# A change to a kernel

A Trainium2 kernel in raw Bass. Each change is traced through the code before it is run; then its result is given, and at the end why.

## The inputs

The reference program's inputs, by name, type and shape:

~~~text
x: float32 [50000, 256]
src: int32 [12500]
dst: int32 [12500]
edge_attr_64: float32 [12500, 64]
edge_weight: float32 [12500]
node_type_100: int32 [50000]
L0_gnn_W_qkv: float32 [768, 256]
L0_gnn_b_qkv: float32 [768]
L0_gnn_W_ff: float32 [256, 256]
L0_gnn_b_ff: float32 [256]
L1_gnn_embed_table: float32 [100, 256]
L1_gnn_W_dist: float32 [64, 256]
L1_gnn_b_dist: float32 [256]
L1_gnn_W_comb: float32 [512, 256]
L1_gnn_b_comb: float32 [256]
~~~

## The kernel

This version passes the check below. Parts that the changes do not touch are left out, as marked.

~~~python
from contextlib import ExitStack
import concourse.bass as bass
from concourse import mybir
import numpy as np
P = 128
ALU = mybir.AluOpType
ACT = mybir.ActivationFunctionType
AX = mybir.AxisListType
F32 = mybir.dt.float32
BF16 = mybir.dt.bfloat16
I32 = mybir.dt.int32
F32R = mybir.dt.float32r
EPS = 1e-5
FAR = 1.0e30
# ... lines 15 to 19 left out
def build(nc, x, src, dst, attr, weight, ntype, w_qkv, b_qkv, w_ff, b_ff, table, w_dist, b_dist, w_comb, b_comb, out):
    N, D = x.shape
    E, RBF = attr.shape
    SPECIES = table.shape[0]
    DC = D // P
    HD = 32
    HPC = P // HD
    SCALE = float(1.0 / np.sqrt(HD))
# ... lines 28 to 35 left out
    EB = 2 * P
    B = -(-E // EB)
    T = 2 * B
    FULL_T, REST_E = divmod(E, P)
    TL = 7
    NCH = T // TL
    CH = TL * P
    H8 = D // HD
    RC = NCH * H8
    assert NCH * TL == T and RC <= P
# ... lines 46 to 48 left out
    assert T == FULL_T + 1 and B % 2 == 1 and T <= P
    LEAD = 9
    AFTER = LEAD + B
    ctx = ExitStack()
    def sb(name, shape, dt=F32):
        return ctx.enter_context(nc.sbuf_tensor(name, shape, dt))
    def sem(name):
        return ctx.enter_context(nc.semaphore(name))
    def sems(name):
        return [sem(f"{name}{i}") for i in range(2)]
    ps = ctx.enter_context(nc.psum_tensor("ps", [P, 8, 512], F32))
    def bank(k):
        return ps[:, k, :].rearrange("p (c n) -> p c n", c=2)
# ... lines 62 to 91 left out
    idx = sb("idx", [P, B, 6], I32)
    src_i = sb("src_i", [P, T], I32)
    cut = sb("cut", [P, B, 2])
# ... lines 95 to 102 left out
    att = sb("att", [P, T * H8])
# ... lines 104 to 120 left out
    on = sb("on", [P, SLOTS, ROWS * D])
    flags = sb("flags", [RC, 3])
    row4 = sb("row4", [1, 3, RC])
    thr, far = (sb(n, [1, 4, RC]) for n in ("thr", "far"))
    lr = sb("lr", [1, 2, RC + 2])
    cr = sb("cr", [1, 2, RC])
    carry = sb("carry", [RC, 2, 2])
    dch = sb("dch", [RC, CH + 2], I32)
    dcf = sb("dcf", [RC, CH + 2])
# ... lines 130 to 132 left out
    sorting = ExitStack()
    def so(name, shape, dt=F32):
        return sorting.enter_context(nc.sbuf_tensor(name, shape, dt))
    pairs_i = so("pairs_i", [T, 2, P], I32)
    pairs_gt = so("pairs_gt", [T, P])
    descents = so("descents", [T, 1])
    dst_chunk = so("dst_chunk", [P, CHUNK], I32)
    place, less, tied, early_tied = (so(n, [P, CHUNK]) for n in ("place", "less", "tied", "early_tied"))
    s_dst, s_src, edge_i, rank_i = (so(n, [P, T], I32) for n in ("s_dst", "s_src", "edge_i", "rank_i"))
    s_wgt, dst_f, edge_f, rank = (so(n, [P, T]) for n in ("s_wgt", "dst_f", "edge_f", "rank"))
    part = so("part", [P, 1])
    m_rank, m_src, m_dst = (so(n, [P, 1], I32) for n in ("m_rank", "m_src", "m_dst"))
    m_wgt = so("m_wgt", [P, 1])
    m_attr = so("m_attr", [P, RBF])
    sorting.close()
    softmax = ExitStack()
    def sx(name, shape, dt=F32):
        return softmax.enter_context(nc.sbuf_tensor(name, shape, dt))
# ... lines 151 to 157 stand in the diff
        return last_pass.enter_context(nc.sbuf_tensor(name, shape, dt))
    atc = lp("atc", [P, 2, RBF + 1])
    atT = lp("atT", [RBF + 1, EB])
    hot = lp("hot", [P, EB], F32R)
    off = lp("off", [P, EB])
    emb = lp("emb", [P, 2, EB])
    ev, num, zeT = (lp(n, [P, 2, 2, EB]) for n in ("ev", "num", "zeT"))
    agg = lp("agg", [P, 3, 2, EB])
    est = lp("est", [P, 2, 6])
    emv = lp("emv", [P, 2, 2])
    esd1, er1, ess, esd2, er2 = (lp(n, [P, 2]) for n in ("esd1", "er1", "ess", "esd2", "er2"))
    t2 = lp("t2", [P, 2, D])
    ye, oe = (lp(n, [P, 2, 2, D]) for n in ("ye", "oe"))
    ejunk = lp("ejunk", [P, 2, D])
    last_pass.close()
    xs, xd = (sb(n, [P, 2, 2, D]) for n in ("xs", "xd"))
    xs_hi, xs_lo, xd_hi, xd_lo = (sb(n, [P, 2, EB], F32R) for n in ("xs_hi", "xs_lo", "xd_hi", "xd_lo"))
    ze_hi, ze_lo = (z_hi[:, :, c, :].rearrange("p a (c n) -> p a c n", c=2) for c in range(DC))
    num_hi, num_lo = (z_lo[:, :, c, :].rearrange("p a (c n) -> p a c n", c=2) for c in range(DC))
    xdT, vT = (sb(n, [P, 2, 2, EB]) for n in ("xdT", "vT"))
# ... lines 178 to 252 left out
    e_xdc = sem("receiver_rows_copied")
# ... lines 254 to 258 left out
    e_kp = sem("k_product")
    e_vp = sem("v_product")
    e_q = sem("q_copied")
    e_v = sem("v_ready")
    e_prod = sem("qk_ready")
    e_att = sem("scores_ready")
    e_xdo = sems("receiver_rows_stored")
    e_vo = sems("values_stored")
    c_pad = sem("chunk_pads_set")
    c_dst = sem("chunk_receivers_landed")
    c_flt = sem("chunk_receivers_float")
    c_mask = sem("chunk_masks_ready")
    c_neg = sem("chunk_offsets_ready")
    c_same = sem("same_receiver_stored")
    c_att = sem("chunk_scores_transposed")
    c_step = sem("chunk_steps_done")
    STEPS = ("flag0", "flag1", "flags", "running_maximum", "chunk_maximum", "flag_rows", "link0", "link1", "link2", "links", "far_links",
             "maximum_rows", "scan0", "maximum_scans", "shift0", "maximum_carries", "maximum_columns", "maximum0", "maximum", "difference",
# ... lines 277 to 282 stand in the diff
    c_out = sem("attention_stored")
    l_ev = sems("values_and_attention_landed")
    l_x = sems("receiver_columns_landed")
    l_s = sems("same_receiver_landed")
    e_tb = sems("types_landed")
    e_at = sems("attributes_landed")
    e_sc = sems("scatter_landed")
    e_ev = sem("weighted_values_ready")
    e_num = sem("attention_sums_ready")
    e_atc = sem("attributes_scaled")
    e_atp = sem("attributes_transposed")
    e_atT = sem("attributes_copied")
    e_hot = sem("onehot_ready")
    e_off = sem("squared_type_distances")
    e_embp = sem("embedding_product")
    e_emb = sem("embedding_copied")
    e_wdp = sem("filter_product")
    e_msg = sem("messages_ready")
# ... lines 301 to 325 left out
    xd_o = nc.dram_tensor("xd_o", [B, P, 2 * EB], F32).ap()
    v_o = nc.dram_tensor("v_o", [B, P, 2 * EB], F32).ap()
    a_o = nc.dram_tensor("a_o", [H8, T * P], F32).ap()
# ... lines 329 to 334 left out
    attr_blocks = attr_o[0:(B - 1) * EB, :].rearrange("(b t p) r -> b p t r", t=2, p=P)
    ntype_rows = ntype.rearrange("(n a) -> n a", a=1)
    def inside(g):
        return 0 <= g < G
    def size(g):
        return (REST_P, REST_J) if g == G - 1 else (P, ROWS)
    def half(g, j):
        return 2 + (2 * g + j // 2) % 3
    def relaxed(g):
        return g < LEAD or g >= AFTER
    def split(g):
        return 3 if not relaxed(g + 1) else 2 if g < AFTER + B // 2 else 1
    def within(b):
        return 0 <= b < B
    def in_parts(g):
        return within(g - LEAD)
    def lows(g):
        return DC * min(max(g - LEAD, 0), B)
    def flat(a):
        return a.rearrange("p c n -> p (c n)")
# ... lines 355 to 360 stand in the diff
            sp.dma_start(wc[:], w_comb.rearrange("(c p) n -> p c n", p=P)).then_inc(s_w1, 16)
            sp.dma_start(bc[:], b_comb.rearrange("(a n) -> a n", a=1).to_broadcast([P, D])).then_inc(s_w1, 16)
            sp.dma_start(bff_row[:], b_ff.rearrange("(a n) -> a n", a=1).to_broadcast([P, D])).then_inc(s_w1, 16)
            sp.dma_start(bff_col[:], b_ff.rearrange("(c p) -> p c", p=P)).then_inc(s_w1, 16)
            sp.dma_start(xin[:, 0, :], x_steps[0]).then_inc(n_x[0], 16)
            sp.wait_ge(s_pad, 1)
            for k, a in enumerate((dst, dst[1:E])):
                n = a.shape[0]
                full = n // P
                sp.dma_start(pairs_i[0:full, k, :], a[0:full * P].rearrange("(t p) -> t p", p=P)).then_inc(o_rows, 16)
                sp.dma_start(pairs_i[full:full + 1, k, 0:n - full * P],
                             a[full * P:n].rearrange("(t p) -> t p", t=1)).then_inc(o_rows, 16)
            for g in range(1, SLOTS):
                sp.dma_start(xin[:, g, :], x_steps[g]).then_inc(n_x[g], 16)
            for to, a in ((src_o, src), (dst_o, dst), (weight_o, weight)):
                sp.dma_start(to.rearrange("(a n) -> a n", n=CHUNK // 2), a.rearrange("(a n) -> a n", n=CHUNK // 2)).then_inc(o_copied, 16)
        def load(g):
# ... lines 378 to 410 left out
        def row(a, lo, hi):
            return a[lo:hi].rearrange("(a n) -> a n", a=1)
        def chunk_load(t):
            if t == 0:
                sp.wait_ge(c_pad, 2)
                sp.dma_start(dch[0:H8, 1:CH + 2], row(dst_o, 0, CH + 1).to_broadcast([H8, CH + 1])).then_inc(c_dst, 16)
            elif t < NCH - 1:
                sp.dma_start(dch[H8 * t:H8 * (t + 1), :], row(dst_o, CH * t - 1, CH * (t + 1) + 1).to_broadcast([H8, CH + 2])).then_inc(c_dst, 16)
            else:
                n = E - (NCH - 1) * CH + 1
                sp.dma_start(dch[RC - H8:RC, 0:n], row(dst_o, E - n, E).to_broadcast([H8, n])).then_inc(c_dst, 16)
        def keep_values(b):
            par = b % 2
            sp.wait_ge(e_v, 2 * (b + 1))
            sp.dma_start(v_o[b], flat(vT[:, par])).then_inc(e_vo[par], 16)
        def keep_receivers(b):
            par = b % 2
            sp.wait_ge(e_xdc, b + 1)
            sp.dma_start(xd_o[b], flat(xdT[:, par])).then_inc(e_xdo[par], 16)
        def same_store(t):
            sp.wait_ge(c_mask, 1)
            sp.dma_start(row(same_o, CH * t, CH * (t + 1)), same_c[H8 * t:H8 * t + 1, :]).then_inc(c_same, 16)
# ... lines 433 to 437 left out
        def attribute_load(n):
            par = n % 2
            after(sp, e_atc, 3 * (n - 1))
            if n == B - 1:
# ... lines 442 to 449 left out
        def attention_load(n):
            par = n % 2
            after(sp, e_ev, n - 1)
            for q in range(HPC):
                sp.dma_start(abc[q * HD:(q + 1) * HD, par],
                             a_o[q:H8:HPC, EB * n:EB * (n + 1)].rearrange("(a c) n -> a c n", a=1).to_broadcast([HD, DC, EB])).then_inc(l_ev[par], 16)
# ... lines 456 to 465 left out
        for g in range(G):
# ... lines 467 to 484 left out
            if g == AFTER + 2 or g == AFTER + 3:
                for t in range(NCH // 2):
                    same_store(t + (g - AFTER - 2) * (NCH // 2))
            if g == AFTER + 27:
                sp.wait_ge(c_step, step["attention"])
                sp.dma_start(a_o.rearrange("h (t j) -> t h j", t=NCH), a_c[:]).then_inc(c_out, 16)
            if g == AFTER + 28:
                for par in range(2):
                    n = len(range(par, B, 2))
                    sp.wait_ge(e_xdo[par], 16 * n)
                    sp.wait_ge(e_vo[par], 16 * n)
                sp.wait_ge(c_same, 16 * NCH)
                sp.wait_ge(o_attr, 16)
            if g == AFTER + 29 or g == AFTER + 30:
                value_load(g - AFTER - 29)
                same_load(g - AFTER - 29)
            if g == AFTER + 31 or g == AFTER + 32:
                receiver_load(g - AFTER - 31)
                attribute_load(g - AFTER - 31)
            if g == AFTER + 34:
                sp.wait_ge(s_tyc, 1)
                sp.dma_start(type_rows.rearrange("(t p) -> t p", p=P), ty_rows[:]).then_inc(s_tys, 16)
            if g == AFTER + 36:
# ... lines 508 to 510 left out
            if g == AFTER + 37 or g == AFTER + 38:
                sp.wait_ge(c_out, 16)
                attention_load(g - AFTER - 37)
        for g in range(G - 3, G):
            store(g)
        for i in range(-1, B):
            if 2 <= i + 1 < B:
                same_load(i + 1)
            if 2 <= i + 2 < B:
                value_load(i + 2)
                attention_load(i + 2)
            if 2 <= i + 3 < B:
                attribute_load(i + 3)
            if 2 <= i < B:
                receiver_load(i)
            if 2 <= i + 3 < B:
# ... lines 527 to 530 left out
    def _(pool):
# ... lines 532 to 541 left out
        pool.memset(dch[:, 0:CH + 1], -7).then_inc(c_pad, 1)
        pool.memset(dch[:, CH + 1:CH + 2], -9).then_inc(c_pad, 1)
# ... lines 544 to 558 left out
        def z_add(g):
# ... lines 560 to 566 left out
            pool.tensor_tensor(z, xx, bb, ALU.add).then_inc(n_z, 1)
# ... lines 568 to 594 left out
        def final(g):
# ... lines 596 to 601 left out
            scale = r2[0:np_, q, split(g):nj].rearrange("p (j a) -> p j a", a=1).to_broadcast([np_, n, D])
            pool.tensor_tensor(rows[0], rows[1], scale, ALU.mult).then_inc(n_od, 1)
# ... lines 604 to 615 left out
        def weigh(n):
# ... lines 617 to 619 left out
            pool.tensor_tensor(ev[:, par], abc[:, par], v2[:, par], ALU.mult).then_inc(e_ev, 1)
        def edge_z_low(n):
# ... lines 622 to 624 left out
            pool.tensor_tensor(flat(ze_lo[:, n % 2]), flat(zeT[:, n % 2]), flat(ze_hi[:, n % 2]), ALU.subtract).then_inc(e_zl, 1)
        def sum_low(n):
# ... lines 627 to 629 left out
            pool.tensor_tensor(flat(num_lo[:, n % 2]), flat(num[:, n % 2]), flat(num_hi[:, n % 2]), ALU.subtract).then_inc(e_nl, 1)
# ... lines 631 to 637 left out
        for g in range(G):
# ... lines 639 to 644 left out
            if within(b):
                type_gather(b)
                if b % 2 == 1:
                    type_gather(B + b // 2)
            if B + B // 2 + g - AFTER in range(B + B // 2, T):
                type_gather(B + B // 2 + g - AFTER)
# ... lines 651 to 658 left out
            if g == AFTER + 1:
                pool.wait_ge(c_mask, 1)
                pool.tensor_scalar(neg_a[:], same_c[:], FAR, -FAR, ALU.mult, ALU.add).then_inc(c_neg, 1)
            if g == AFTER + 2:
                pool.wait_ge(c_mask, 2)
                pool.tensor_scalar(neg_b[:], next_c[:], FAR, -FAR, ALU.mult, ALU.add).then_inc(c_neg, 1)
            if g == AFTER + 5:
                pool.wait_ge(c_mask, 3)
                pool.wait_ge(c_step, step["running_maximum"])
                pool.tensor_scalar(neg_a[:], first_c[:], FAR, -FAR, ALU.mult, ALU.add).then_inc(c_neg, 1)
            if g == AFTER + 6:
                pool.wait_ge(c_mask, 4)
                pool.wait_ge(c_step, step["chunk_maximum"])
                pool.tensor_scalar(neg_b[:], last_c[:], FAR, -FAR, ALU.mult, ALU.add).then_inc(c_neg, 1)
            if g == AFTER + 26:
# ... lines 674 to 677 left out
        pool.wait_ge(c_step, step["attention"])
        pool.wait_ge(c_out, 16)
        pool.wait_ge(c_same, 16 * NCH)
        for i in range(-1, B + 5):
# ... lines 682 to 692 left out
        for par in range(2):
            pool.wait_ge(e_sc[par], 32 * len(range(par, B, 2)))
    @block.tensor
    def _(pe):
        mm = pe.matmul
        pe.wait_ge(s_id, 1)
        def x_transposes(g):
# ... lines 700 to 702 left out
            for c in range(DC):
# ... lines 704 to 706 left out
                for j in range(nj):
                    last = pe.transpose(ps[:, c, j * P:j * P + np_], xin[0:np_, q, j * D + c * P:j * D + (c + 1) * P], ident[0:np_, 0:np_])
                last.then_inc(n_tp, 1)
        def z_product(g, h):
# ... lines 711 to 713 left out
            if in_parts(g):
                pe.wait_ge(s_mix, 4)
                pe.wait_ge(n_zl, lows(g + 1))
                for j in range(2 * h, 2 * h + 2):
                    to = ps[:, half(g, j), (j % 2) * D:(j % 2 + 1) * D]
                    for k in range(DC):
                        hi, lo = (a[:, g % 2, k, j * P:(j + 1) * P] for a in (z_hi, z_lo))
                        mm(to, hi, mix_hi[:, k, :], start=k == 0, stop=False)
                        mm(to, hi, mix_lo[:, k, :], start=False, stop=False)
                        last = mm(to, lo, mix_hi[:, k, :], start=False, stop=k == DC - 1)
                last.then_inc(n_y, 1)
                return
            for j in range(2 * h, min(2 * h + 2, nj)):
                for k in range(DC):
                    last = mm(ps[0:np_, half(g, j), (j % 2) * D:(j % 2 + 1) * D],
                              zT[:, g % 2, k, j * P:j * P + np_], w_mix[:, k, :], start=k == 0, stop=k == DC - 1)
            last.then_inc(n_y, 1)
        def edge_columns():
            pe.wait_ge(o_flag, 1)
            pe.wait_ge(s_ef, 1)
            for k in range(4):
                last = pe.transpose(ps[:, C, k * T:(k + 1) * T], rows_f[:, k, :], ident[0:T, 0:T])
            last.then_inc(s_ep, 1)
        def weight_transposes(k):
# ... lines 738 to 740 left out
            for r in range(4 * DC):
                pe.transpose(ps[:, A + r // 4, (r % 4) * P:(r % 4 + 1) * P], w_raw[:, r, k * P:(k + 1) * P], ident[:]).then_inc(s_wtp, 1)
# ... lines 743 to 755 left out
        def edge_product(to, hi, lo, o, bias):
            for t in range(2):
# ... lines 758 to 760 left out
                for k in range(DC):
                    mm(to[:, t, :], hi[:, k, e:e + P], w_hi[:, k, o:o + D], start=k == 0 and not bias, stop=False)
                    mm(to[:, t, :], hi[:, k, e:e + P], w_lo[:, k, o:o + D], start=False, stop=False)
                    last = mm(to[:, t, :], lo[:, k, e:e + P], w_hi[:, k, o:o + D], start=False, stop=k == DC - 1)
            return last
        def q_product(b):
# ... lines 767 to 769 left out
            edge_product(bank(C), xd_hi, xd_lo, 0, False).then_inc(e_qp, 1)
        def k_product(b):
            pe.wait_ge(e_xsh, b + 1)
            pe.wait_ge(e_xsl, b + 1)
            pe.wait_ge(e_xdc, b + 1)
            edge_product(bank(A), xs_hi, xs_lo, D, True).then_inc(e_kp, 1)
        def v_product(b):
            to = bank(A + 1)
            for c in range(2):
                o = 2 * D + c * P
                for k in range(DC):
                    mm(to[:, c, :], w_hi[:, k, o:o + P], xs_hi[:, k, :], start=k == 0, stop=False)
                    mm(to[:, c, :], w_hi[:, k, o:o + P], xs_lo[:, k, :], start=False, stop=False)
                    last = mm(to[:, c, :], w_lo[:, k, o:o + P], xs_hi[:, k, :], start=False, stop=k == DC - 1)
            last.then_inc(e_vp, 1)
        def score_chunks():
            pe.wait_ge(e_att, B)
            pe.wait_ge(e_prod, B)
            pe.wait_ge(e_v, 2 * B)
            for g in range(TL):
# ... lines 790 to 801 stand in the diff
        def carry_columns(n):
            pe.wait_ge(c_step, step["sum_carries" if n else "maximum_carries"])
            for k in range(2):
                last = mm(ps[0:RC, C, 3 * P + k:3 * P + k + 1], cr[0:1, k, :], one_col[0:1, :], start=True, stop=True)
# ... lines 806 to 812 stand in the diff
            par = n % 2
            pe.wait_ge(e_nh, n + 1)
            pe.wait_ge(e_nl, n + 1)
            after(pe, e_z, 2 * (n - 1))
            for c in range(2):
                to = bank(FF[par])[:, c, :]
                for k in range(DC):
                    hi, lo = (w[:, k, c * P:(c + 1) * P] for w in (wff_hi, wff_lo))
                    mm(to, hi, num_hi[:, par, k, :], start=k == 0, stop=False)
                    mm(to, hi, num_lo[:, par, k, :], start=False, stop=False)
                    last = mm(to, lo, num_hi[:, par, k, :], start=False, stop=k == DC - 1)
            last.then_inc(e_ffp, 1)
        def z_rows(n):
            par = n % 2
            pe.wait_ge(e_z, 2 * (n + 1))
            after(pe, e_st, n)
            for t in range(2):
                for c in range(DC):
# ... lines 831 to 839 left out
        def mix(n):
# ... lines 841 to 843 left out
            for t in range(2):
                for k in range(DC):
                    hi, lo = (a[:, n % 2, k, t * P:(t + 1) * P] for a in (ze_hi, ze_lo))
                    mm(bank(MIX)[:, t, :], hi, mix_hi[:, k, :], start=k == 0, stop=False)
                    mm(bank(MIX)[:, t, :], hi, mix_lo[:, k, :], start=False, stop=False)
                    last = mm(bank(MIX)[:, t, :], lo, mix_hi[:, k, :], start=False, stop=k == DC - 1)
# ... lines 850 to 854 left out
        def attribute_columns(n):
            pe.wait_ge(e_atc, 3 * (n + 1))
            after(pe, e_atT, n)
            for t in range(2):
                last = pe.transpose(ps[0:RBF + 1, AT, t * P:(t + 1) * P], atc[:, t, :], ident[:])
# ... lines 860 to 876 left out
        for k in range(DC):
            last = mm(ps[:, 3, 0:D], ones_mean[:], wc[:, k, :], start=k == 0, stop=k == DC - 1)
# ... lines 879 to 881 left out
        mm(ps[0:1, C, 0:1], descents[:], one_col[0:T, :], start=True, stop=True).then_inc(o_sum, 1)
        pe.wait_ge(s_wready, 2)
        for g in range(G):
# ... lines 885 to 903 left out
            if g == AFTER + 1:
                score_chunks()
            if g == AFTER + 4:
                chunk_ends(0)
            if g == AFTER + 7:
                chunk_ends(1)
            if g == AFTER + 9:
                carry_columns(0)
            if g == AFTER + 16:
                chunk_ends(2)
            if g == AFTER + 18:
                carry_columns(1)
            if g == AFTER + 33:
# ... lines 917 to 922 left out
        for i in range(-1, B + 2):
# ... lines 924 to 940 left out
    def _(act):
        def zT_copy(g):
            for c in range(DC):
# ... lines 944 to 946 left out
                act.activation(to[:, g % 2, c, :], ps[:, c, :], ACT.Identity, bias=bff_col[:, c:c + 1]).then_inc(n_tc, 1)
# ... lines 948 to 953 left out
        def squares(g, h):
# ... lines 955 to 958 left out
            for j in range(2 * h, min(2 * h + 2, nj)):
                last = act.activation(junk[0:np_, j, :], yn[0:np_, q, j * D:(j + 1) * D], ACT.Square,
                                      scale=float(D ** -0.5), accum_out=ss[0:np_, q, j:j + 1])
# ... lines 962 to 968 left out
        def final(g):
# ... lines 970 to 973 left out
            for j in range(split(g)):
                last = act.activation(on[0:np_, q, j * D:(j + 1) * D], yn[0:np_, q, j * D:(j + 1) * D], ACT.Copy,
                                      scale=r2[0:np_, q, j:j + 1])
            last.then_inc(n_oa, 1)
        def weight_copies(k):
            act.wait_ge(s_wtp, 8 * k + 4)
            act.activation(w_hi[:, k, 0:2 * D], ps[:, A, :], ACT.Copy).then_inc(s_wtc, 1)
            act.wait_ge(s_wtp, 8 * k + 8)
            act.activation(w_hi[:, k, 2 * D:3 * D], ps[:, A + 1, 0:D], ACT.Copy).then_inc(s_wtc, 1)
            act.activation(wff_hi[:, k, :], ps[:, A + 1, D:2 * D], ACT.Copy).then_inc(s_wtc, 1)
        def bias_copies():
            act.wait_ge(s_w, 16 * 7)
            act.activation(b_raw[:, 2, :], bc[:], ACT.Copy).then_inc(s_blow, 1)
            act.wait_ge(s_blow, 1)
            act.activation(b_rows[0:1], b_raw[0:1], ACT.Copy).then_inc(s_brow, 1)
            act.activation(b_hi[HD:HD + 1], b_raw[HD:HD + 1], ACT.Copy).then_inc(s_blow, 1)
        def parts(n):
# ... lines 991 to 993 left out
            act.activation(flat(xd_hi), ps[:, A, :], ACT.Copy).then_inc(e_xdh, 1)
            after(act, e_xdo[par], 16 * (n // 2))
            act.activation(flat(xdT[:, par]), ps[:, A, :], ACT.Copy).then_inc(e_xdc, 1)
            act.wait_ge(e_xsp, n + 1)
            after(act, e_vp, n)
            act.activation(flat(xs_hi), ps[:, A + 1, :], ACT.Copy).then_inc(e_xsh, 1)
        def v_copy(b):
            par = b % 2
            act.wait_ge(e_vp, b + 1)
            after(act, e_vo[par], 16 * (b // 2))
            for c in range(2):
                act.activation(vT[:, par, c, :], bank(A + 1)[:, c, :], ACT.Identity, bias=bqkv[:, 4 + c:5 + c]).then_inc(e_v, 1)
        def scaled(n):
            par = n % 2
            act.wait_ge(e_at[par], 16 * (n // 2 + (2 if n == B - 1 else 1)))
            after(act, e_atp, n)
            for t in range(2):
                act.activation(atc[:, t, 0:RBF], at[:, par, t, :], ACT.Copy, scale=cut[:, n, t:t + 1]).then_inc(e_atc, 1)
            act.activation(atc[:, :, RBF], cut[:, n, 0:2], ACT.Copy).then_inc(e_atc, 1)
        def attribute_copy(n):
            act.wait_ge(e_atp, n + 1)
            after(act, e_wdp, n)
            act.activation(atT[:], ps[0:RBF + 1, 5, 0:EB], ACT.Copy).then_inc(e_atT, 1)
        def onehot(n):
# ... lines 1018 to 1022 left out
            act.activation(hot[0:SPECIES, :], off[0:SPECIES, :], ACT.Relu, bias=one_col[0:SPECIES, :], scale=-1.0).then_inc(e_hot, 1)
        def embedding_copy(n):
            act.wait_ge(e_embp, n + 1)
            after(act, e_msg, n)
            act.activation(flat(emb), ps[:, 6, :], ACT.Copy).then_inc(e_emb, 1)
# ... lines 1028 to 1031 left out
        def edge_z_high(n):
            act.wait_ge(e_z, 2 * (n + 1))
            after(act, e_mixp, n - 1)
            act.activation(flat(ze_hi[:, n % 2]), flat(zeT[:, n % 2]), ACT.Copy).then_inc(e_zh, 1)
        def sum_high(n):
            act.wait_ge(e_num, 2 * (n + 1))
            after(act, e_ffp, n - 1)
            act.activation(flat(num_hi[:, n % 2]), flat(num[:, n % 2]), ACT.Copy).then_inc(e_nh, 1)
        def agg_term(n):
            act.wait_ge(e_aggp, n + 1)
            after(act, e_y, 2 * n)
            act.activation(flat(t2), ps[:, 4, :], ACT.Copy).then_inc(e_t2, 1)
        def edge_squares(n):
# ... lines 1045 to 1047 left out
            for t in range(2):
                last = act.activation(ejunk[:, t, :], ye[:, par, t, :], ACT.Square, scale=float(D ** -0.5), accum_out=ess[:, t:t + 1])
# ... lines 1050 to 1053 left out
        def edge_final(n):
# ... lines 1055 to 1057 left out
            for t in range(2):
                act.activation(oe[:, par, t, :], ye[:, par, t, :], ACT.Copy, scale=er2[:, t:t + 1]).then_inc(e_oe, 1)
# ... lines 1060 to 1064 left out
        for g in range(G):
# ... lines 1066 to 1073 left out
                zT_copy(g + 1)
            if g == 4:
                act.wait_ge(s_echain, 7)
                act.activation(ct[:, 3, :], ct[:, 2, :], ACT.Sin, bias=half_pi[:], scale=-float(np.pi) / CUTOFF).then_inc(s_sin, 1)
            if inside(g - 1):
                squares(g - 1, 1)
                std2(g - 1)
            if not relaxed(g):
                zT_copy(g + 1)
            if inside(g - 2):
                final(g - 2)
            if g == 5:
                bias_copies()
            if g == 6 or g == 7:
                weight_copies(g - 6)
            if g == 3:
                act.wait_ge(s_wready, 2)
                for k in range(DC):
# ... lines 1092 to 1099 stand in the diff
                act.activation(ty_rows[:], ps[0:T, A, 0:P], ACT.Copy).then_inc(s_tyc, 1)
        squares(G - 1, 0)
        final(G - 2)
        squares(G - 1, 1)
        std2(G - 1)
        final(G - 1)
        act.wait_ge(c_out, 16)
        act.wait_ge(c_same, 16 * NCH)
        scaled(0)
        onehot(0)
        for i in range(-1, B + 4):
            if within(i - 2):
                edge_z_high(i - 2)
            if within(i + 1):
                attribute_copy(i + 1)
            if within(i + 2):
                scaled(i + 2)
            if within(i):
# ... lines 1118 to 1131 left out
    def _(dve):
# ... lines 1133 to 1140 left out
        for c in range(DC):
            dve.tensor_tensor(wc[:, c, c * P:(c + 1) * P], wc[:, c, c * P:(c + 1) * P], ident[:], ALU.add).then_inc(s_wchain, 1)
        dve.wait_ge(s_wchain, 2)
        dve.tensor_reduce(wc_mean[:], wc[:], AX.X, ALU.add).then_inc(s_wsum, 1)
        dve.tensor_reduce(bc_mean[:], bc[:], AX.X, ALU.add).then_inc(s_wsum, 1)
        dve.wait_ge(s_wsum, 2)
        dve.tensor_scalar(wc_mean[:], wc_mean[:], 1.0 / D, None, ALU.mult).then_inc(s_wsum, 1)
        dve.tensor_scalar(bc_mean[:], bc_mean[:], 1.0 / D, None, ALU.mult).then_inc(s_wsum, 1)
        dve.wait_ge(s_wsum, 4)
        for c in range(2 * DC):
            dve.tensor_scalar(wc[:, c, :], wc[:, c, :], wc_mean[:, c:c + 1], None, ALU.subtract).then_inc(s_wchain, 1)
        dve.tensor_scalar(bc[:], bc[:], bc_mean[:], None, ALU.subtract).then_inc(s_wchain, 1)
        dve.wait_ge(s_wchain, 7)
        dve.wait_ge(s_cm, 1)
        for c in range(DC):
            dve.tensor_tensor(w_mix[:, c, :], wc[:, c, :], ps[:, 3, 0:D], ALU.subtract).then_inc(s_wready, 1)
# ... lines 1157 to 1159 left out
        dve.tensor_reduce(descents[:], pairs_gt[:], AX.X, ALU.add).then_inc(o_desc, 1)
        dve.wait_ge(o_sum, 1)
        dve.tensor_copy(unsorted[:], ps[0:1, 7, 0:1]).then_inc(o_flag, 1)
        dve.wait_ge(o_flag, 1)
        def compare(c, t):
# ... lines 1165 to 1170 left out
            dve.scalar_tensor_tensor(out=early_tied[:], in0=place[:], scalar=e, in1=tied[:], op0=ALU.is_lt, op1=ALU.mult).then_inc(q_step, 1)
            dve.wait_ge(q_step, n + 3)
            own(dve, s_dve_passed)
            dve.tensor_tensor(less[:], less[:], early_tied[:], ALU.add).then_inc(q_step, 1)
            dve.wait_ge(q_step, n + 4)
            own(dve, s_dve_passed)
            dve.tensor_reduce(part[:], less[:], AX.X, ALU.add).then_inc(q_part, 1)
            dve.wait_ge(q_part, c * T + t + 1)
            own(dve, s_dve_passed)
            dve.tensor_tensor(r, r, part[:], ALU.add).then_inc(q_step, 1)
            dve.wait_ge(q_step, n + 5)
            own(dve, s_dve_passed)
        with dve.If(dve.value_load(unsorted[0:1, 0:1], min_val=0, max_val=E) > 1):
# ... lines 1184 to 1190 left out
            with dve.Fori(0, CHUNKS) as c:
# ... lines 1192 to 1195 left out
                dve.tensor_scalar(edge_f[:], edge_f[:], -float(CHUNK), None, ALU.add).then_inc(q_shift, 1)
# ... lines 1197 to 1205 left out
        def edge_cutoffs():
            dve.wait_ge(s_ep, 1)
            dve.tensor_copy(cols[:].rearrange("p k t -> p (k t)"), ps[:, 7, 0:4 * T]).then_inc(s_ec, 1)
            dve.wait_ge(s_ec, 1)
            dve.scalar_tensor_tensor(out=ct[:, 0, :], in0=cols[:, 3, :], scalar=-1.0, in1=cols[:, 3, :], op0=ALU.mult, op1=ALU.max).then_inc(s_echain, 1)
            dve.wait_ge(s_echain, 1)
            dve.tensor_scalar(ct_i[:], ct[:, 0, :], 0.5 / CUTOFF, None, ALU.mult).then_inc(s_echain, 1)
# ... lines 1213 to 1215 left out
            dve.scalar_tensor_tensor(out=ct[:, 2, :], in0=ct[:, 1, :], scalar=-2.0 * CUTOFF, in1=ct[:, 0, :], op0=ALU.mult, op1=ALU.add).then_inc(s_echain, 1)
            dve.wait_ge(s_echain, 4)
            dve.scalar_tensor_tensor(out=ct[:, 0, :], in0=ct[:, 2, :], scalar=-1.0, in1=ct[:, 2, :], op0=ALU.mult, op1=ALU.max).then_inc(s_echain, 1)
            dve.wait_ge(s_echain, 5)
            dve.tensor_scalar(ct[:, 1, :], ct[:, 0, :], -1.0, 2.0 * CUTOFF, ALU.mult, ALU.add).then_inc(s_echain, 1)
            dve.wait_ge(s_echain, 6)
            dve.tensor_tensor(ct[:, 2, :], ct[:, 0, :], ct[:, 1, :], ALU.min).then_inc(s_echain, 1)
        def edge_indices():
            dve.wait_ge(s_sin, 1)
            dve.tensor_scalar(ct[:, 0, :], ct[:, 3, :], 0.5, 0.5, ALU.mult, ALU.add).then_inc(s_echain, 1)
            dve.tensor_tensor(ct[:, 1, :], cols[:, 1, :], cols[:, 2, :], ALU.is_equal).then_inc(s_echain, 1)
            dve.wait_ge(s_echain, 9)
            dve.scalar_tensor_tensor(out=cut[:], in0=pairs(cols[:, 3, :]), scalar=CUTOFF, in1=pairs(ct[:, 0, :]), op0=ALU.is_lt, op1=ALU.mult).then_inc(s_echain, 1)
            dve.scalar_tensor_tensor(out=idx[:, :, 4:6], in0=pairs(ct[:, 1, :]), scalar=SKIP, in1=pairs(cols[:, 1, :]), op0=ALU.mult, op1=ALU.add).then_inc(s_echain, 1)
# ... lines 1230 to 1234 left out
            dve.tensor_scalar(lane[:], lane_i[:], -1.0, None, ALU.mult).then_inc(s_idx, 1)
# ... lines 1236 to 1250 left out
        def rstd1(g):
# ... lines 1252 to 1255 left out
            dve.reciprocal(r1[0:np_, q, 0:nj], sd1[0:np_, q, 0:nj]).then_inc(n_r1, 1)
        def y(g, h):
# ... lines 1258 to 1264 left out
            for j in range(2 * h, min(2 * h + 2, nj)):
                last = dve.scalar_tensor_tensor(out=yn[0:np_, q, j * D:(j + 1) * D], in0=ps[0:np_, half(g, j), (j % 2) * D:(j % 2 + 1) * D],
                                                scalar=r1[0:np_, q, j:j + 1], in1=bc[0:np_, :], op0=ALU.mult, op1=ALU.add)
            last.then_inc(n_yy, 1)
        def rstd2(g):
# ... lines 1270 to 1274 left out
            dve.reciprocal(r2[0:np_, q, 0:nj], sd2[0:np_, q, 0:nj]).then_inc(n_r2, 1)
        def final(g):
# ... lines 1277 to 1280 left out
            for j in range(split(g), nj):
                last = dve.tensor_scalar(on[0:np_, q, j * D:(j + 1) * D], yn[0:np_, q, j * D:(j + 1) * D],
                                         r2[0:np_, q, j:j + 1], None, ALU.mult, ALU.add, accum_out=row_sum[0:np_, q, j:j + 1])
            last.then_inc(n_od, 1)
        def receiver_low(n):
# ... lines 1286 to 1288 left out
            dve.tensor_tensor(xd_lo[:], bank(A), xd_hi[:], ALU.subtract).then_inc(e_xdl, 1)
        def source_low(n):
            dve.wait_ge(e_xsh, n + 1)
            after(dve, e_vp, n)
            dve.tensor_tensor(xs_lo[:], bank(A + 1), xs_hi[:], ALU.subtract).then_inc(e_xsl, 1)
        def z_low(g):
            for c in range(DC):
                dve.wait_ge(n_tc, 2 * g + c + 1)
                after(dve, n_y, 2 * (g - 1))
                dve.scalar_tensor_tensor(out=z_lo[:, g % 2, c, :], in0=ps[:, c, :], scalar=bff_col[:, c:c + 1], in1=z_hi[:, g % 2, c, :],
                                         op0=ALU.add, op1=ALU.subtract).then_inc(n_zl, 1)
        by_chunk = att[:].rearrange("p (g r h) -> p r g h", g=TL, h=H8)
        def q_rows(b):
            dve.wait_ge(e_qp, b + 1)
            after(dve, e_att, b)
            dve.tensor_tensor(qr[:], bank(C), b_raw[:, 0:1, :].to_broadcast([P, 2, D]), ALU.add).then_inc(e_q, 1)
        def scores(b):
            dve.wait_ge(e_kp, b + 1)
            dve.wait_ge(e_q, b + 1)
            dve.tensor_tensor(prod[:], ps[:, A, :], flat(qr), ALU.mult).then_inc(e_prod, 1)
            dve.wait_ge(e_prod, b + 1)
            heads = prod[:].rearrange("p (t h f) -> p t h f", t=2, f=HD)
            r, g = divmod(2 * b, TL)
            if g + 1 < TL:
                dve.tensor_reduce(by_chunk[:, r, g:g + 2, :], heads, AX.X, ALU.add).then_inc(e_att, 1)
            else:
                dve.tensor_reduce(by_chunk[:, r, g, :], heads[:, 0], AX.X, ALU.add)
                dve.tensor_reduce(by_chunk[:, r + 1, 0, :], heads[:, 1], AX.X, ALU.add).then_inc(e_att, 1)
        def weight_low(k):
            dve.wait_ge(s_wtc, 3 * (k + 1))
            dve.tensor_tensor(w_lo[:, k, 0:2 * D], ps[:, A, :], w_hi[:, k, 0:2 * D], ALU.subtract).then_inc(s_wlo, 1)
            dve.tensor_tensor(w_lo[:, k, 2 * D:3 * D], ps[:, A + 1, 0:D], w_hi[:, k, 2 * D:3 * D], ALU.subtract).then_inc(s_wlo, 1)
            dve.tensor_tensor(wff_lo[:, k, :], ps[:, A + 1, D:2 * D], wff_hi[:, k, :], ALU.subtract).then_inc(s_wlo, 1)
        def bias_parts():
            dve.wait_ge(s_blow, 2)
            dve.tensor_tensor(b_rows[HD:HD + 1], b_raw[HD:HD + 1], b_hi[HD:HD + 1], ALU.subtract).then_inc(s_brow, 1)
        def table_parts():
            dve.wait_ge(s_w, 16 * 7)
# ... lines 1327 to 1333 stand in the diff
            for j in range(k):
                last = dve.tensor_copy(row4[0:1, j, :].rearrange("p (h t) -> p h t", h=H8), src[:, j])
            last.then_inc(c_step, 1)
            dve.wait_ge(c_step, step[("flag_rows", "maximum_rows", "sum_rows")[n]])
        def carries(n, link, first, op):
            dve.tensor_tensor_scan(out=lr[0:1, 0, 1:RC + 1], data0=link[0:1, 2, :], data1=row4[0:1, 0, :], initial=first, op0=op[0], op1=op[1]).then_inc(c_step, 1)
            dve.tensor_tensor_scan(out=lr[0:1, 1, 1:RC + 1][:, ::-1], data0=link[0:1, 3, ::-1], data1=row4[0:1, 1, ::-1], initial=first, op0=op[0], op1=op[1]).then_inc(c_step, 1)
            dve.wait_ge(c_step, step["sum_scans" if n else "maximum_scans"])
            for k in range(2):
                dve.tensor_tensor(cr[0:1, k, :].rearrange("p (t h) -> p h t", h=H8), lr[0:1, k, 2 * k:2 * k + RC].rearrange("p (h t) -> p h t", h=H8),
                                  link[0:1, k, :].rearrange("p (h t) -> p h t", h=H8), op[0]).then_inc(c_step, 1)
        def carry_in(n):
            dve.wait_ge(c_colp, n + 1)
# ... lines 1347 to 1352 stand in the diff
                dve.tensor_copy(dcf[:], dch[:]).then_inc(c_flt, 1)
            elif k == 0:
                dve.wait_ge(c_flt, 1)
                dve.tensor_tensor(same_c[:], dcf[:, 1:CH + 1], dcf[:, 0:CH], ALU.is_equal).then_inc(c_mask, 1)
            elif k == 1:
                dve.tensor_tensor(next_c[:], dcf[:, 1:CH + 1], dcf[:, 2:CH + 2], ALU.is_equal).then_inc(c_mask, 1)
            elif k == 2:
                dve.tensor_scalar(first_c[:], dcf[:, 1:CH + 1], dcf[:, 1:2], None, ALU.is_equal, ALU.add, accum_out=mask_sum[:, 0:1]).then_inc(c_mask, 1)
                dve.wait_ge(c_mask, 3)
                dve.tensor_copy(flags[:, 0:1], same_c[:, 0:1]).then_inc(c_step, 1)
                dve.tensor_copy(flags[:, 1:2], first_c[:, CH - 1:CH]).then_inc(c_step, 1)
                dve.tensor_copy(flags[:, 2:3], next_c[:, CH - 1:CH]).then_inc(c_step, 1)
            elif k == 3:
# ... lines 1366 to 1383 stand in the diff
            elif k == 8:
                dve.wait_ge(c_step, step["far_links"])
                in_rows(1, 2)
                carries(0, far, -FAR, (ALU.add, ALU.max))
# ... lines 1388 to 1425 stand in the diff
            dve.wait_ge(e_ev, n + 1)
            after(dve, e_num, 2 * n)
            after(dve, e_nh, n - 1)
            after(dve, e_nl, n - 1)
            for c in range(2):
                dve.tensor_tensor_scan(out=num[:, par, c, :], data0=sbc[:, par, :], data1=ev[:, par, c, :],
                                       initial=num[:, 1 - par, c, EB - 1:EB] if n else 0.0, op0=ALU.mult, op1=ALU.add).then_inc(e_num, 1)
        def edge_z(n):
            par = n % 2
            dve.wait_ge(e_ffp, n + 1)
            dve.wait_ge(l_x[par], 16 * (n // 2 + 1))
            after(dve, e_zp, n - 1)
            after(dve, e_zh, n - 1)
            after(dve, e_zl, n - 1)
            for c in range(2):
                dve.scalar_tensor_tensor(out=zeT[:, par, c, :], in0=bank(par)[:, c, :], scalar=bff_col[:, c:c + 1], in1=xd2[:, par, c, :],
                                         op0=ALU.add, op1=ALU.add).then_inc(e_z, 1)
        def messages(n):
# ... lines 1444 to 1447 left out
            dve.tensor_tensor(bank(7), bank(7), emb[:], ALU.mult).then_inc(e_msg, 1)
            dve.wait_ge(e_msg, n + 1)
            after(dve, e_aggp, n - 2)
            for c in range(2):
                dve.tensor_tensor_scan(out=agg[:, now, c, :], data0=sbc[:, par, :], data1=bank(7)[:, c, :],
                                       initial=agg[:, past, c, EB - 1:EB] if n else 0.0, op0=ALU.mult, op1=ALU.add).then_inc(e_agg, 1)
# ... lines 1454 to 1463 left out
        def edge_y(n):
# ... lines 1465 to 1467 left out
            dve.reciprocal(er1[:], esd1[:]).then_inc(e_r1, 1)
# ... lines 1469 to 1472 left out
            for t in range(2):
                dve.scalar_tensor_tensor(out=ye[:, par, t, :], in0=bank(3)[:, t, :], scalar=er1[:, t:t + 1], in1=t2[:, t, :],
                                         op0=ALU.mult, op1=ALU.add).then_inc(e_y, 1)
        def edge_rstd2(n):
            dve.wait_ge(e_s2, n + 1)
            after(dve, e_oe, 2 * n)
            dve.reciprocal(er2[:], esd2[:]).then_inc(e_r2, 1)
# ... lines 1480 to 1483 left out
        for g in range(G):
# ... lines 1485 to 1521 left out
            if g == 4:
                dve.wait_ge(s_mix, 2)
                for k in range(DC):
                    dve.tensor_tensor(mix_lo[:, k, :], w_mix[:, k, :], mix_hi[:, k, :], ALU.subtract).then_inc(s_mix, 1)
# ... lines 1526 to 1529 left out
            if g >= AFTER + 4:
                softmax_step(g - AFTER)
# ... lines 1532 to 1536 left out
        for i in range(B + 4):
# ... lines 1538 to 1567 left out
~~~

## The check

Each version is built for the chip and then run in the instruction-level simulator with its race detector on. The run must end, and the outputs must be finite and agree with the reference within bounds. A version can fail by a data race, a semaphore race, a deadlock, NaN or inf, wrong values, a read of memory that it has not written, or a refusal by the build. The simulator fills memory that was never written with NaN and refuses most reads of bytes that still belong to an earlier tile.

## Change 1, to the kernel above

~~~diff
--- before.py
+++ after.py
@@ -151,7 +151,8 @@
     neg_a, neg_b, run_c, seg_c, ex_c, a_c = (sx(n, [RC, CH]) for n in ("neg_a", "neg_b", "run_c", "seg_c", "ex_c", "a_c"))
     under_edges = sx("under_edges", [RC, 7 * D])
     same_c, next_c, first_c, last_c = (sx(n, [RC, CH]) for n in ("same_c", "next_c", "first_c", "last_c"))
-    mask_sum = sx("mask_sum", [RC, 2])
+    mask_sum = sx("mask_sum", [RC, 3])
+    ends_c = sx("ends_c", [RC, 2])
     softmax.close()
     last_pass = ExitStack()
     def lp(name, shape, dt=F32):
@@ -277,6 +278,8 @@
              "running_sum", "chunk_sum", "sum_rows", "scan1", "sum_scans", "shift1", "sum_carries", "sum_columns", "sum0", "sum", "reciprocal",
              "attention")
     step = {name: k + 1 for k, name in enumerate(STEPS)}
+    c_sc = sem("scores_copied")
+    c_ends = sem("chunk_end_columns")
     c_edge = sem("chunk_ends_transposed")
     c_colp = sem("carries_in_columns")
     c_ex = sem("exponential_ready")
@@ -355,6 +358,7 @@
     def own(eng, passed):
         eng.sem_inc(passed, 1)
     A, AB, C = 5, slice(5, 7), 7
+    chunks_c = ps[0:RC, AB, :].rearrange("p a n -> p (a n)")[:, 0:CH]
     @block.sync
     def _(sp):
         with nc.allow_non_contiguous_dma(reason="bias columns, once"):
@@ -790,12 +794,13 @@
                 last = pe.transpose(ps[0:RC, A + g // 4, (g % 4) * P:(g % 4 + 1) * P], att[:, g * RC:(g + 1) * RC], ident[:])
             last.then_inc(c_att, 1)
         def chunk_ends(n):
-            pe.wait_ge(c_step, step[("flags", "flag_rows", "chunk_sum")[n]])
+            pe.wait_ge(c_step, step[("flags", "links", "chunk_sum")[n]])
             if n == 0:
                 pe.wait_ge(e_q, B)
             else:
+                pe.wait_ge(c_ends, n)
                 pe.wait_ge(c_step, step[("", "chunk_maximum", "maximum_columns")[n]])
-            of = [flags[:, k:k + 1] for k in range(3)] if n == 0 else [seg_c[:, CH - 1:CH], seg_c[:, 0:1]]
+            of = [flags[:, k:k + 1] for k in range(3)] if n == 0 else [ends_c[:, 1:2], ends_c[:, 0:1]]
             for k, col in enumerate(of):
                 last = mm(ps[0:1, C, k * P:k * P + RC], col, ident[0:RC, 0:RC], start=True, stop=True)
             last.then_inc(c_edge, 1)
@@ -806,7 +811,7 @@
             last.then_inc(c_colp, 1)
         def type_transposes():
             pe.wait_ge(n_tf, 1)
-            pe.wait_ge(c_step, step["difference"])
+            pe.wait_ge(c_step, step["attention"])
             pe.transpose(ps[0:T, A, 0:P], tyf[:], ident[:]).then_inc(s_tyt, 1)
         FF, ZP, MIX, AGG, AT, EMB, WD = (0, 1), 2, 3, 4, 5, 6, 7
         def ff(n):
@@ -1092,8 +1097,15 @@
                     act.activation(mix_hi[:, k, :], w_mix[:, k, :], ACT.Copy).then_inc(s_mix, 1)
             if within(b):
                 v_copy(b)
+            if g == AFTER + 2:
+                act.wait_ge(c_att, 1)
+                for par in range(2):
+                    act.wait_ge(e_xdo[par], 16 * len(range(par, B, 2)))
+                    act.wait_ge(e_vo[par], 16 * len(range(par, B, 2)))
+                act.activation(ex_c[:], chunks_c, ACT.Copy).then_inc(c_sc, 1)
             if g == AFTER + 13:
                 act.wait_ge(c_step, step["difference"])
+                act.activation(chunks_c, run_c[:], ACT.Exp, scale=SCALE).then_inc(c_ex, 1)
                 act.activation(ex_c[:], run_c[:], ACT.Exp, scale=SCALE).then_inc(c_ex, 1)
             if g == AFTER + 33:
                 act.wait_ge(s_tyt, 1)
@@ -1327,7 +1339,6 @@
             dve.tensor_copy(tab2[:, 0, :], tab[:]).then_inc(s_tab, 1)
             dve.wait_ge(s_tab, 1)
             dve.tensor_tensor(tab2[:, 1, :], tab[:], tab2[:, 0, :], ALU.subtract).then_inc(s_tab, 1)
-        scores_c = ps[0:RC, AB, :].rearrange("p a n -> p (a n)")[:, 0:CH]
         def in_rows(n, k):
             dve.wait_ge(c_edge, n + 1)
             src = ps[0:1, C, 0:k * P].rearrange("p (k n) -> p k n", n=P)[:, :, 0:RC].rearrange("p k (t h) -> p k h t", h=H8)
@@ -1347,6 +1358,8 @@
             dve.tensor_copy(carry[:, n, :], ps[0:RC, C, 3 * P:3 * P + 2]).then_inc(c_step, 1)
             dve.wait_ge(c_step, step["sum_columns" if n else "maximum_columns"])
         MASKS = {22: -2, 26: 0, 30: 1, 34: 2, 38: 3}
+        def chunk_end_columns():
+            dve.tensor_copy(ends_c[:], chunks_c[:, 0:CH:CH - 1]).then_inc(c_ends, 1)
         def softmax_step(k):
             if k == -2:
                 dve.wait_ge(c_dst, 16 * NCH)
@@ -1366,18 +1379,23 @@
                 dve.tensor_scalar(last_c[:], dcf[:, 1:CH + 1], dcf[:, CH:CH + 1], None, ALU.is_equal, ALU.add, accum_out=mask_sum[:, 1:2]).then_inc(c_mask, 1)
             elif k == 4:
                 dve.wait_ge(c_neg, 1)
-                dve.wait_ge(c_att, 1)
-                dve.tensor_tensor_scan(out=run_c[:], data0=neg_a[:], data1=scores_c, initial=-FAR, op0=ALU.add, op1=ALU.max).then_inc(c_step, 1)
+                dve.wait_ge(c_sc, 1)
+                dve.tensor_tensor_scan(out=chunks_c, data0=neg_a[:], data1=chunks_c, initial=-FAR, op0=ALU.add, op1=ALU.max).then_inc(c_step, 1)
             elif k == 5:
                 dve.wait_ge(c_neg, 2)
                 dve.wait_ge(c_step, step["running_maximum"])
-                dve.tensor_tensor_scan(out=seg_c[:, ::-1], data0=neg_b[:, ::-1], data1=run_c[:, ::-1], initial=-FAR, op0=ALU.add, op1=ALU.max).then_inc(c_step, 1)
+                dve.tensor_tensor_scan(out=chunks_c[:, ::-1], data0=neg_b[:, ::-1], data1=chunks_c[:, ::-1], initial=-FAR, op0=ALU.add, op1=ALU.max).then_inc(c_step, 1)
+                dve.wait_ge(c_step, step["chunk_maximum"])
+                chunk_end_columns()
             elif k == 6:
                 in_rows(0, 3)
-                dve.tensor_copy(thr[0:1, 0, :], row4[0:1, 0, :]).then_inc(c_step, 1)
-                dve.tensor_copy(thr[0:1, 1, :], row4[0:1, 2, :]).then_inc(c_step, 1)
-                dve.tensor_tensor(thr[0:1, 2, :], row4[0:1, 0, :], row4[0:1, 1, :], ALU.mult).then_inc(c_step, 1)
-                dve.tensor_tensor(thr[0:1, 3, :], row4[0:1, 2, :], row4[0:1, 1, :], ALU.mult).then_inc(c_step, 1)
+                marks = ps[0:1, C, 0:3 * P].rearrange("p (k n) -> p k n", n=P)[:, :, 0:RC].rearrange("p k (t h) -> p k h t", h=H8)
+                links = [thr[0:1, j, :].rearrange("p (h t) -> p h t", h=H8) for j in range(4)]
+                both = row4[0:1, 1, :].rearrange("p (h t) -> p h t", h=H8)
+                dve.tensor_copy(links[0], marks[:, 0]).then_inc(c_step, 1)
+                dve.tensor_copy(links[1], marks[:, 2]).then_inc(c_step, 1)
+                dve.tensor_tensor(links[2], marks[:, 0], both, ALU.mult).then_inc(c_step, 1)
+                dve.tensor_tensor(links[3], marks[:, 2], both, ALU.mult).then_inc(c_step, 1)
             elif k == 7:
                 dve.wait_ge(c_step, step["links"])
                 dve.tensor_scalar(far[:], thr[:], FAR, -FAR, ALU.mult, ALU.add).then_inc(c_step, 1)
@@ -1388,38 +1406,40 @@
             elif k == 10:
                 carry_in(0)
                 dve.wait_ge(c_neg, 3)
-                dve.scalar_tensor_tensor(out=run_c[:], in0=neg_a[:], scalar=carry[:, 0, 0:1], in1=seg_c[:], op0=ALU.add, op1=ALU.max).then_inc(c_step, 1)
+                dve.scalar_tensor_tensor(out=chunks_c, in0=neg_a[:], scalar=carry[:, 0, 0:1], in1=chunks_c, op0=ALU.add, op1=ALU.max).then_inc(c_step, 1)
             elif k == 11:
                 dve.wait_ge(c_neg, 4)
                 dve.wait_ge(c_step, step["maximum0"])
-                dve.scalar_tensor_tensor(out=a_c[:], in0=neg_b[:], scalar=carry[:, 0, 1:2], in1=run_c[:], op0=ALU.add, op1=ALU.max).then_inc(c_step, 1)
+                dve.scalar_tensor_tensor(out=chunks_c, in0=neg_b[:], scalar=carry[:, 0, 1:2], in1=chunks_c, op0=ALU.add, op1=ALU.max).then_inc(c_step, 1)
             elif k == 12:
                 dve.wait_ge(c_step, step["maximum"])
-                dve.tensor_tensor(run_c[:], scores_c, a_c[:], ALU.subtract).then_inc(c_step, 1)
+                dve.tensor_tensor(run_c[:], ex_c[:], chunks_c, ALU.subtract).then_inc(c_step, 1)
             elif k == 14:
-                dve.wait_ge(c_ex, 1)
-                dve.tensor_tensor_scan(out=run_c[:], data0=same_c[:], data1=ex_c[:], initial=0.0, op0=ALU.mult, op1=ALU.add).then_inc(c_step, 1)
+                dve.wait_ge(c_ex, 2)
+                dve.tensor_tensor_scan(out=chunks_c, data0=same_c[:], data1=chunks_c, initial=0.0, op0=ALU.mult, op1=ALU.add).then_inc(c_step, 1)
             elif k == 15:
                 dve.wait_ge(c_step, step["running_sum"])
-                dve.tensor_tensor_scan(out=seg_c[:, ::-1], data0=next_c[:, ::-1], data1=run_c[:, ::-1], initial=0.0, op0=ALU.mult, op1=ALU.max).then_inc(c_step, 1)
+                dve.tensor_tensor_scan(out=chunks_c[:, ::-1], data0=next_c[:, ::-1], data1=chunks_c[:, ::-1], initial=0.0, op0=ALU.mult, op1=ALU.max).then_inc(c_step, 1)
+                dve.wait_ge(c_step, step["chunk_sum"])
+                chunk_end_columns()
             elif k == 17:
                 in_rows(2, 2)
                 carries(1, thr, 0.0, (ALU.mult, ALU.add))
             elif k == 19:
                 carry_in(1)
-                dve.scalar_tensor_tensor(out=run_c[:], in0=first_c[:], scalar=carry[:, 1, 0:1], in1=seg_c[:], op0=ALU.mult, op1=ALU.add).then_inc(c_step, 1)
+                dve.scalar_tensor_tensor(out=chunks_c, in0=first_c[:], scalar=carry[:, 1, 0:1], in1=chunks_c, op0=ALU.mult, op1=ALU.add).then_inc(c_step, 1)
             elif k == 20:
                 dve.wait_ge(c_step, step["sum0"])
-                dve.scalar_tensor_tensor(out=a_c[:], in0=last_c[:], scalar=carry[:, 1, 1:2], in1=run_c[:], op0=ALU.mult, op1=ALU.add).then_inc(c_step, 1)
+                dve.scalar_tensor_tensor(out=chunks_c, in0=last_c[:], scalar=carry[:, 1, 1:2], in1=chunks_c, op0=ALU.mult, op1=ALU.add).then_inc(c_step, 1)
             elif 21 <= k < 25:
                 lo, hi = (k - 21) * (CH // 4), (k - 20) * (CH // 4)
                 dve.wait_ge(c_step, step["sum"])
-                last = dve.reciprocal(run_c[:, lo:hi], a_c[:, lo:hi])
+                last = dve.reciprocal(chunks_c[:, lo:hi], chunks_c[:, lo:hi])
                 if k == 24:
                     last.then_inc(c_step, 1)
             elif k == 25:
                 dve.wait_ge(c_step, step["reciprocal"])
-                dve.tensor_tensor(a_c[:], ex_c[:], run_c[:], ALU.mult).then_inc(c_step, 1)
+                dve.tensor_tensor(a_c[:], ex_c[:], chunks_c, ALU.mult).then_inc(c_step, 1)
         def sums(n):
             par = n % 2
             dve.wait_ge(l_s[par], 16 * (n // 2 + 1))
~~~

### Trace

1. Hunks in order.
 - `mask_sum` grows to [RC, 3], and `ends_c` [RC, 2] is new in SBUF.
 - Semaphores `c_sc` and `c_ends` are new.
 - `chunks_c` names banks 5 and 6, columns 0:CH (CH = 7*128 = 896), in place of `scores_c`.
 - `chunk_ends(1)` waits for "links" instead of "flag_rows". `chunk_ends(1)` and `(2)` also wait on `c_ends` and read `ends_c`.
 - `type_transposes` waits for "attention" instead of "difference".
 - ScalarE copies the scores into `ex_c` at AFTER+2, and at AFTER+13 writes the exponential to both PSUM and SBUF.
 - VectorE adds `chunk_end_columns`. Scans, maxima, sums and reciprocals run in place in `chunks_c`, and step 6 reads its marks directly from bank 7.

2. Geometry. `T == 2*B`, B odd and T = 7*NCH give an even NCH with RC = 8*NCH <= 128. `chunks_c` is 3584 bytes per partition: all of bank 5 and columns 0:384 of bank 6. Its seven transposes fill exactly 4+3 blocks of 128, so no unwritten column is read. `chunks_c[:, 0:CH:CH-1]` picks 0 and 895, two elements, which matches `ends_c`.

3. Does the early write of `ex_c` land on live data? Softmax tiles share their base with `xs, xd` and later tensors. With D = 256 (DC = 2 is implied by the two-chunk layouts), `neg_a, neg_b, run_c, seg_c` take 0 to 14336, and `ex_c` takes 14336 to 17920. On the other side, `xs, xd` end at 8192, the four hi/lo tensors at 16384, `xdT` at 20480 and `vT` at 24576. So `ex_c` covers `xd_lo` and the start of `xdT`.
 - `xd_lo` is read by PE in `q_product`. `c_att` is incremented on a later PE transpose, and matmuls complete in program order, so `act.wait_ge(c_att, 1)` closes that.
 - `xdT` is read by DMAs. The waits for `16 * len(range(par, B, 2))` on `e_xdo[par]` are the full totals for each parity, so every store has landed.

4. Could those waits deadlock ScalarE? `c_att` needs `e_att` B, `e_prod` B and `e_v` 2B. The last comes from ScalarE's own `v_copy`, placed just before the new block. The stores need `e_xdc` B and `e_v` 2B, both from earlier ScalarE work. SP's issue points for the last stores are left out. `final(g - 2)` stands before the new block in ScalarE's trip, so row stores up to AFTER are not held by it. The printed lines show no cycle. VectorE reaches its `c_sc` wait only at AFTER+4.

5. Step 4: `dve.wait_ge(c_sc, 1)` replaces `c_att`. It implies `c_att` and also orders the overwrite of the scores after ScalarE's read. Operands: `neg_a` in SBUF and one PSUM input, within the one-PSUM-input limit that the Trainium skill's PSUM page states for VectorE. Output is fp32, so the 4-byte write rule holds. Nothing needs the scores in PSUM later, because step 12 uses `ex_c[:]`.

6. Step 5 waits for "running_maximum", scans backwards in place (same pattern in and out), waits for "chunk_maximum", then copies the ends and brings `c_ends` to 1. Pool rewrites `neg_a` after "running_maximum" and `neg_b` after "chunk_maximum", which still are the scans that read them.

7. Step 6: `in_rows(0, 3)` increments once for "flag_rows" and waits for it. Then four increments follow, link0 to "links", as in `STEPS`. The old `thr` rows came from `row4` in (h t) order. The new ones view `thr` as (h t) and read PSUM permuted to h t, so the values match. Products have one PSUM input, `marks`, and one SBUF input, `both`. Is bank 7 overwritten during these reads? `chunk_ends(1)` waits for "links", the last of the four, on an in-order engine. That closes it.

8. `chunk_ends(1)` reads `ends_c` after `c_ends` >= 1, with column 1 (element 895) first and then column 0, the old order. Step 15 rewrites `ends_c`; before that, step 8's `in_rows(1, 2)` waited for `c_edge` 2, so PE's read has finished. The second copy makes `c_ends` 2, which `chunk_ends(2)` awaits.

9. Steps 10 to 12: step 10 overwrites `chunks_c` after `carry_in(0)`, which depends on the PE round trip and so on the ends copy. Step 11 waits for "maximum0" and step 12 for "maximum". Step 12 reads `ex_c` and `chunks_c` and writes `run_c`; its previous tenants at bytes 7168 to 10752 were `xd` and `xs_hi` and `xs_lo`, consumed by PE before `c_att`.

10. AFTER+13: ScalarE waits for "difference". Both readers of the old contents, `ex_c` and `chunks_c`, are in that instruction, so both activations are free to write. `c_ex` goes to 2, and step 14 waits for 2, so there is no bank overlap between ScalarE and VectorE. An earlier value of 1 releases no printed wait.

11. Steps 14, 15, 19 and 20: each waits on the prior step or, at 19, on `carry_in(1)`, whose chain goes through `c_edge` 3. Old `seg_c` and `run_c` operands map to `chunks_c` one for one. The first overwrite of the exponential in PSUM does no harm, as step 25 takes it from `ex_c`. The reciprocals cover four disjoint quarters of 224; the third, 448:672, spans the bank border, like the scans. Step 25 writes `a_c`, over `xdT` and `vT` bytes whose stores VectorE knows to be finished through `c_sc`.

12. Other PE writes to banks 5 and 6 in the window: node work uses banks 0, 1 and, by `half`, 2 to 4; ends and carries use bank 7. The next writer of A is `type_transposes`, which now waits for "attention", after step 25's read. AT and EMB work of the last pass shares banks 5 and 6. Its first issue, after PE's `g` loop, is left out; that is far beyond step 25, and the visible `attribute_columns(0)` needs `e_atc`, which ScalarE gives only after `c_out`, hence after "attention".

13. The added tensor data in SBUF is 12 bytes at the end of the softmax stack, above the masks. `mask_sum`'s third column is never used; `ends_c` is live from step 5 to `chunk_ends(2)`. Loads from AFTER+29 follow SP's wait for "attention". Two more semaphores are added; the total cannot be formed.

14. Weighing: values are unchanged, since the copy is fp32 and the exponential is evaluated twice from the same input. The riskiest new access is the early write to `ex_c` over `xd_lo` and `xdT`, closed by the `c_att`, `e_xdo` and `e_vo` waits. What remains is the unseen placement of SP's stores, and acceptance of two-bank in-place scans, which the Trainium skill does not forbid. The forecast is a pass.

Verdict before the run: it passes the check (chance of passing: 85 in 100).

### Result

The version passed the check. It also gave the right result on a Trainium2 chip.

## Why change 1 passed

A near version failed with a data race:

~~~text
RaceCondition: Single-core race (core 0)
WRITE(ex_c) without proper synchronization with prior op READ(xdT) that updates receiver_rows_stored0 to 400, but this WRITE only waited on receiver_rows_stored0 >= 384. The prior op is SDMA packets on HWDGE queue of SP (qSPDynamicHW) engines 0,1,2,3,4,5,6,7,8,9,10,11,12,13,14,15 (#254 on engine 0).
Prior Instruction I-646 :  SP DMACopy wait:S[receiver_rows_copied]>=49 out=[dt.float32@xd_o_set+3145728:[[512, 128], [1, 512]]] in=[dt.float32@xdT_set:[[1024, 128], [1, 512]]] queue=qSPDynamicHW mode=Copy oob_is_err=True cce_op=AluOpType.bypass single_packet=False ant_dge_precooked=True  update:S[receiver_rows_stored0]+=16
[cut]
~~~

From that version to this one:

~~~diff
--- before.py
+++ after.py
@@ -1100,4 +1100,7 @@
             if g == AFTER + 2:
                 act.wait_ge(c_att, 1)
+                for par in range(2):
+                    act.wait_ge(e_xdo[par], 16 * len(range(par, B, 2)))
+                    act.wait_ge(e_vo[par], 16 * len(range(par, B, 2)))
                 act.activation(ex_c[:], chunks_c, ACT.Copy).then_inc(c_sc, 1)
             if g == AFTER + 13:
~~~

The weakest place is the early `act.activation(ex_c[:], chunks_c, ACT.Copy)` at `g == AFTER + 2`. By the printed allocation order with D = 256, `ex_c` takes bytes 14336 to 17920 of the shared region. `xdT` starts at 16384, so the copy overwrites the first 1536 bytes of its parity 0 half.

That half is still the source of `sp.dma_start(xd_o[b], flat(xdT[:, par]))`. The near version waited only for `c_att`, which says nothing about that DMA. Its message names the pair. The store waits for `receiver_rows_copied` >= 49, so b = 48, and it raises `receiver_rows_stored0` to 400. ScalarE had waited only for 384, which is `after(act, e_xdo[par], 16 * (n // 2))` at n = 48.

The added loop waits for `16 * len(range(par, B, 2))`. With B = 49 that is 16 * 25 = 400 for parity 0, the full total.

The deciding rule is in the DMA skill page and the message: a DMA's full completion count shows that it has finished with its bytes; the count of an earlier store, here 384, does not. The `e_vo` waits cover `vT`, which `ex_c` does not reach. The later write to `a_c` does, and VectorE inherits those waits through `c_sc`. A version without only the `e_vo` waits was not run.

The trace in hindsight. The forecast was right. Step 3 decided it: it placed `ex_c` over `xd_lo` and the start of `xdT`, and named the `e_xdo` totals. The near run confirms that overlap.



Step 4 rested on SP's left-out store positions; the pass settles that doubt for this build, as it does the doubt over in-place scans across two banks. Step 12 closed bank 5 by `attribute_columns(0)`, but the wait before the first embedding product into bank 6 is not printed. Step 13 counted the 12 added bytes without asking which later tensor shares the bytes of `ends_c`; those allocations are left out.

To carry over. When a write into shared SBUF is moved earlier or to another engine, list the earlier tenants of those exact bytes, DMA sources included. A sure cure is that the writing engine waits for the full final count of each such DMA, or inherits that wait; the count left by a double-buffering wait does not cover the last one.
